# Rework of the output epilogue (bias, ReLU, residual) and of the closing steps of the four-group GNN layer

A Trainium2 kernel in raw Bass, reviewed for correctness before it was run.

## The reference

~~~python
import numpy as np
import jax
import jax.numpy as jnp
def _softmax(x, axis=-1):
    return jax.nn.softmax(x, axis=axis)
def _gelu(x):
    return jax.nn.gelu(x, approximate=True)
def _silu(x):
    return jax.nn.silu(x)
def _sigmoid(x):
    return jax.nn.sigmoid(x)
def _layernorm(x, axis=-1, eps=1e-05):
    m = jnp.mean(x, axis=axis, keepdims=True)
    v = jnp.var(x, axis=axis, keepdims=True)
    return (x - m) / jnp.sqrt(v + eps)
def _scatter_add(tgt, idx, src, axis=0):
    return tgt.at[idx].add(src)
def _segment_sum(src, seg, n):
    return jax.ops.segment_sum(src, seg, n)
kernel_name = 'mk_adj_preln_d1_adj_r2_4ea8b2'
def setup_inputs(seed: int=0):
    np.random.seed(seed)
    _w = jnp.asarray
    def _rec_inputs():
        import jax
        import jax.numpy as jnp
        _gk = jax.random.key(seed)
        x = -0.0002928 + 1 * jax.random.normal(jax.random.fold_in(_gk, 1), (8192, 128), jnp.float32)
        _w = (1.0 + jnp.arange(8192, dtype=jnp.float32)) ** (-0.5)
        _w = _w / _w.mean()
        _pij = jnp.clip(0.000488281 * _w[:, None] * _w[None, :], 0.0, 1.0)
        _a = jax.random.uniform(jax.random.fold_in(_gk, 2), (8192, 8192)) < _pij
        _a = jnp.logical_or(_a, jnp.eye(8192, dtype=bool))
        _af = _a.astype(jnp.float32)
        _af = _af * jax.random.uniform(jax.random.fold_in(_gk, 3), (8192, 8192), jnp.float32, 0.05, 1)
        adj = _af
        return (x, adj)
    x, adj = _rec_inputs()
    def _L0_gnn_setup():
        import jax, jax.numpy as jnp
        import numpy as np
        N, D_IN, D_OUT = (8192, 128, 128)
        key = jax.random.key(seed)
        k1, k2, k3, k4 = jax.random.split(key, 4)
        x = jax.random.normal(k1, (N, D_IN), dtype=jnp.float32)
        adj = jax.random.uniform(k2, (N, N), dtype=jnp.float32)
        W = jax.random.normal(k3, (D_IN, D_OUT), dtype=jnp.float32) / np.sqrt(D_IN)
        b = jax.random.normal(k4, (D_OUT,), dtype=jnp.float32) * 0.01
        return {'x': x, 'adj': adj, 'W': W, 'b': b}
    _L0_gnn_all = _L0_gnn_setup()
    _L0_gnn_in = {k: v for k, v in _L0_gnn_all.items() if k in ('W', 'b')}
    del _L0_gnn_all
    return {'x': x, 'adj': adj, 'L0_gnn_W': _L0_gnn_in['W'], 'L0_gnn_b': _L0_gnn_in['b']}
def reference(x, adj, L0_gnn_W, L0_gnn_b):
    import jax
    import jax.numpy as jnp
    def _L0_gnn_ref(x, adj, W, b):
        import jax, jax.numpy as jnp
        import numpy as np
        N, D_IN, D_OUT = (8192, 128, 128)
        support = jnp.matmul(x, W)
        out = jnp.matmul(adj, support) + b
        return jax.nn.relu(out)
    h = jnp.maximum(_layernorm(x, axis=-1), 0.0)
    x = x + _L0_gnn_ref(h, adj, L0_gnn_W, L0_gnn_b)
    return x
_drawn_inputs = setup_inputs
def setup_inputs(seed=0):
    import zlib
    import numpy as np
    out = dict(_drawn_inputs(seed))
    spreads = {}
    factors = {'L0_gnn_b': 8.0}
    for name, (base, spread) in spreads.items():
        noise = np.random.default_rng([zlib.crc32(name.encode()), seed]).standard_normal(out[name].shape)
        drawn = base * np.exp(spread * noise) if base else spread * noise
        out[name] = jnp.asarray(drawn.astype(out[name].dtype))
    for name, factor in factors.items():
        out[name] = (out[name] * factor).astype(out[name].dtype)
    return out
~~~

## The kernel before

This version passed the check below.

~~~python
from contextlib import ExitStack
import concourse.bass as bass
from concourse import mybir
P = 128
BANK = 512
N = 8192
TILES = N // P
COL_BLOCKS = N // BANK
PSUM_BANKS = 8
WIDTHS = [6, 2, 6, 2]
DEPTHS = [1, 3, 1, 3]
FIRST_BLOCK = [0, 6, 8, 14]
FIRST_BANK = [0, 6, 0, 6]
STEPS = [-(-TILES // d) for d in DEPTHS]
FIRST_STEP = [sum(STEPS[:g]) for g in range(len(WIDTHS))]
ALL_STEPS = sum(STEPS)
LAST = ALL_STEPS - 1
RAW_SLOTS, HIGH_SLOTS, LOW_SLOTS = 4, 3, 2
WIDEST = max(w * d for w, d in zip(WIDTHS, DEPTHS)) * BANK
OPENING = [1, 1, 2, 2]
BATCHES = [(0, 1), (1, 4)] + [(t, t + 4) for t in range(4, TILES, 4)]
X_SLOTS = 4
Z_SLOTS = 2
DRAIN_AT = [3, 6, 8, 11, 13, 16]
PROJECT_AFTER, RELU_AFTER, STORE_AFTER = 1, 4, 9
OUT_SLOTS = 2
EPS = 1e-5
ALU = mybir.AluOpType
ACT = mybir.ActivationFunctionType
AXIS = mybir.AxisListType
F32 = mybir.dt.float32
F32R = mybir.dt.float32r
def group_of(t):
    return max(g for g in range(len(WIDTHS)) if FIRST_STEP[g] <= t)
def depth_of(t):
    g = group_of(t)
    return min(DEPTHS[g], TILES - (t - FIRST_STEP[g]) * DEPTHS[g])
def x_slot(j):
    return max(j - 1, 0) % X_SLOTS
def drained_at(t, after):
    for g in range(len(WIDTHS) - 1):
        for c in range(WIDTHS[g]):
            if FIRST_STEP[g + 1] + DRAIN_AT[c] + after == t:
                return FIRST_BLOCK[g] + c
    return None
def bank_of(n):
    g = max(g for g in range(len(WIDTHS)) if FIRST_BLOCK[g] <= n)
    return FIRST_BANK[g] + n - FIRST_BLOCK[g]
def gnn_layer(nc, x_rows, x_blocks, adj_groups, W, b, out_blocks):
    with ExitStack() as ctx:
        def sb(name, shape, dt=F32):
            return ctx.enter_context(nc.sbuf_tensor(name, shape, dt))
        def sem(name):
            return ctx.enter_context(nc.semaphore(name))
        raw = sb("raw", [P, RAW_SLOTS, WIDEST])
        high = sb("high", [P, HIGH_SLOTS, WIDEST], F32R)
        low = sb("low", [P, LOW_SLOTS, WIDEST], F32R)
        h_high = sb("h_high", [P, TILES, P], F32R)
        h_low = sb("h_low", [P, TILES, P], F32R)
        x_sb = sb("x_sb", [P, X_SLOTS, BANK])
        z_sb = sb("z_sb", [P, Z_SLOTS, BANK])
        squares = sb("squares", [P, 4, P])
        neg_sum = sb("neg_sum", [P, TILES])
        neg_mean = sb("neg_mean", [P, TILES])
        sum_squares = sb("sum_squares", [P, TILES])
        var_eps = sb("var_eps", [P, TILES])
        minus_half = sb("minus_half", [P, TILES])
        rstd = sb("rstd", [P, TILES])
        W_sb = sb("W_sb", [P, P])
        W_high = sb("W_high", [P, P], F32R)
        W_low = sb("W_low", [P, P], F32R)
        bias = sb("bias", [P, 1])
        sum_high = sb("sum_high", [P, OUT_SLOTS, BANK], F32R)
        sum_low = sb("sum_low", [P, OUT_SLOTS, BANK], F32R)
        relu_out = sb("relu_out", [P, OUT_SLOTS, BANK])
        banks = ctx.enter_context(nc.psum_tensor("banks", [P, PSUM_BANKS, BANK], F32))
        raw_landed = [sem(f"raw_landed{s}") for s in range(RAW_SLOTS)]
        opening_landed = [sem(f"opening_landed{i}") for i in range(len(OPENING))]
        closing_landed = [sem(f"closing_landed{c}") for c in range(WIDTHS[-1])]
        x_landed = [sem(f"x_landed{s}") for s in range(X_SLOTS)]
        x_first_landed = sem("x_first_landed")
        res_landed = [sem(f"res_landed{s}") for s in range(X_SLOTS)]
        params_landed = sem("params_landed")
        constants_ready = sem("constants_ready")
        summed = sem("summed")
        mean_ready = sem("mean_ready")
        squared = sem("squared")
        var_ready = sem("var_ready")
        rstd_ready = sem("rstd_ready")
        z_ready = sem("z_ready")
        h_high_ready = sem("h_high_ready")
        h_low_ready = sem("h_low_ready")
        W_high_ready = sem("W_high_ready")
        W_low_ready = sem("W_low_ready")
        opening_high = sem("opening_high")
        opening_low = sem("opening_low")
        closing_high = sem("closing_high")
        closing_low = sem("closing_low")
        high_ready = sem("high_ready")
        low_ready = sem("low_ready")
        high_used = sem("high_used")
        products_done = sem("products_done")
        closing_products = sem("closing_products")
        sum_high_ready = sem("sum_high_ready")
        sum_low_ready = sem("sum_low_ready")
        projected = sem("projected")
        relu_ready = sem("relu_ready")
        output_ready = sem("output_ready")
        stored = [sem(f"stored{s}") for s in range(X_SLOTS)]
        block = ctx.enter_context(nc.Block())
        def columns(t):
            g = group_of(t)
            return WIDTHS[g] * depth_of(t) * BANK
        def landed(t):
            return 16 * len([s for s in range(1, t + 1) if s % RAW_SLOTS == t % RAW_SLOTS])
        def x_landed_count(j):
            return 16 * len([i for i in range(1, j + 1) if x_slot(i) == x_slot(j)])
        @block.sync
        def _(sp):
            def load_x(j):
                if j > X_SLOTS:
                    sp.wait_ge(z_ready, BATCHES[j - X_SLOTS][1])
                first, end = BATCHES[j]
                at = first % 4
                into = x_sb[:, x_slot(j), at * P:(at + end - first) * P]
                sp.dma_start(into, x_rows[:, first * P:end * P]) \
                  .then_inc(x_first_landed if j == 0 else x_landed[x_slot(j)], 16)
            def load_residual(n):
                if n < X_SLOTS:
                    sp.wait_ge(z_ready, TILES)
                else:
                    sp.wait_ge(stored[n % X_SLOTS], 16 * (n // X_SLOTS))
                sp.dma_start(x_sb[:, n % X_SLOTS, :], x_blocks[n]).then_inc(res_landed[n % X_SLOTS], 16)
            def store(n):
                sp.wait_ge(output_ready, n + 1)
                sp.dma_start(out_blocks[n], x_sb[:, n % X_SLOTS, :]).then_inc(stored[n % X_SLOTS], 16)
            load_x(0)
            start = 0
            for i, width in enumerate(OPENING):
                cols = slice(start * BANK, (start + width) * BANK)
                sp.dma_start(raw[:, 0, cols], adj_groups[0][0][:, cols]).then_inc(opening_landed[i], 16)
                start += width
                if i == 0:
                    load_x(1)
                if i == 1:
                    load_x(2)
                if i == 2:
                    load_x(3)
            sp.dma_start(W_sb[:, :], W).then_inc(params_landed, 16)
            sp.dma_start(bias[:, :], b).then_inc(params_landed, 16)
            for t in range(1, ALL_STEPS):
                g = group_of(t)
                s = t - FIRST_STEP[g]
                if g == 0 and s % 4 == 1 and s // 4 + 4 < len(BATCHES):
                    load_x(s // 4 + 4)
                if t >= RAW_SLOTS:
                    sp.wait_ge(low_ready, t - RAW_SLOTS + 1)
                if t == LAST:
                    half = columns(t) // WIDTHS[g]
                    for c in range(WIDTHS[g]):
                        cols = slice(c * half, (c + 1) * half)
                        sp.dma_start(raw[:, t % RAW_SLOTS, cols], adj_groups[g][s][:, cols]) \
                          .then_inc(closing_landed[c], 16)
                else:
                    sp.dma_start(raw[:, t % RAW_SLOTS, 0:columns(t)], adj_groups[g][s]) \
                      .then_inc(raw_landed[t % RAW_SLOTS], 16)
                n = drained_at(t, 0)
                if n is not None:
                    load_residual(n)
                n = drained_at(t, STORE_AFTER)
                if n is not None:
                    store(n)
            for t in range(ALL_STEPS, ALL_STEPS + STORE_AFTER):
                n = drained_at(t, STORE_AFTER)
                if n is not None:
                    store(n)
            for n in range(FIRST_BLOCK[-1], COL_BLOCKS):
                load_residual(n)
            for n in range(FIRST_BLOCK[-1], COL_BLOCKS):
                store(n)
            for s in range(X_SLOTS):
                sp.wait_ge(stored[s], 16 * (COL_BLOCKS // X_SLOTS))
        @block.gpsimd
        def _(pool):
            nc.gpsimd.memset(minus_half[:, :], -0.5).then_inc(constants_ready, 1)
            pool.wait_ge(constants_ready, 1)
            for j, (first, end) in enumerate(BATCHES):
                pool.wait_ge(var_ready, j + 1)
                nc.gpsimd.tensor_tensor(rstd[:, first:end], var_eps[:, first:end],
                                        minus_half[:, first:end], ALU.pow).then_inc(rstd_ready, 1)
                pool.wait_ge(rstd_ready, j + 1)
                if j >= 3:
                    pool.wait_ge(h_low_ready, BATCHES[j - Z_SLOTS][1])
                for t in range(first, end):
                    cols = slice(t % 4 * P, t % 4 * P + P)
                    nc.gpsimd.tensor_scalar(z_sb[:, x_slot(j) % Z_SLOTS, cols],
                                            x_sb[:, x_slot(j), cols],
                                            neg_mean[:, t:t + 1], rstd[:, t:t + 1],
                                            ALU.add, ALU.mult).then_inc(z_ready, 1)
        @block.scalar
        def _(act):
            def square(j, tiles):
                act.wait_ge(mean_ready, j + 1)
                for t in tiles:
                    cols = slice(t % 4 * P, t % 4 * P + P)
                    if t >= 4:
                        act.wait_ge(squared, t - 3)
                    nc.scalar.activation(squares[:, t % 4, :], x_sb[:, x_slot(j), cols], ACT.Square,
                                         bias=neg_mean[:, t:t + 1],
                                         accum_out=sum_squares[:, t:t + 1]).then_inc(squared, 1)
            def rectify(j):
                first, end = BATCHES[j]
                act.wait_ge(z_ready, end)
                at = first % 4
                nc.scalar.activation(h_high[:, first:end, :],
                                     z_sb[:, x_slot(j) % Z_SLOTS, at * P:(at + end - first) * P]
                                     .rearrange("p (t d) -> p t d", d=P),
                                     ACT.Relu).then_inc(h_high_ready, 1)
            def opening(i):
                start = sum(OPENING[:i])
                cols = slice(start * BANK, (start + OPENING[i]) * BANK)
                act.wait_ge(opening_landed[i], 16)
                nc.scalar.activation(high[:, 0, cols], raw[:, 0, cols], ACT.Copy).then_inc(opening_high, 1)
            def sum_to_high(n):
                if n >= OUT_SLOTS:
                    act.wait_ge(projected, n - OUT_SLOTS + 1)
                nc.scalar.activation(sum_high[:, n % OUT_SLOTS, :], banks[:, bank_of(n), :],
                                     ACT.Copy).then_inc(sum_high_ready, 1)
            def relu(n):
                act.wait_ge(projected, n + 1)
                if n >= OUT_SLOTS:
                    act.wait_ge(output_ready, n - OUT_SLOTS + 1)
                nc.scalar.activation(relu_out[:, n % OUT_SLOTS, :], banks[:, bank_of(n), :], ACT.Relu,
                                     bias=bias[:, 0:1]).then_inc(relu_ready, 1)
            square(0, range(0, 1))
            opening(0)
            rectify(0)
            opening(1)
            square(1, range(1, 4))
            opening(2)
            rectify(1)
            opening(3)
            act.wait_ge(params_landed, 32)
            nc.scalar.activation(W_high[:, :], W_sb[:, :], ACT.Copy).then_inc(W_high_ready, 1)
            square(2, range(4, 8))
            for t in range(1, ALL_STEPS):
                g = group_of(t)
                s = t - FIRST_STEP[g]
                if t >= HIGH_SLOTS:
                    act.wait_ge(low_ready, t - HIGH_SLOTS + 1)
                    act.wait_ge(high_used, t - HIGH_SLOTS + 1)
                if t == LAST:
                    half = columns(t) // WIDTHS[g]
                    for c in range(WIDTHS[g]):
                        cols = slice(c * half, (c + 1) * half)
                        act.wait_ge(closing_landed[c], 16)
                        nc.scalar.activation(high[:, t % HIGH_SLOTS, cols], raw[:, t % RAW_SLOTS, cols],
                                             ACT.Copy).then_inc(closing_high, 1)
                else:
                    act.wait_ge(raw_landed[t % RAW_SLOTS], landed(t))
                    nc.scalar.activation(high[:, t % HIGH_SLOTS, 0:columns(t)],
                                         raw[:, t % RAW_SLOTS, 0:columns(t)],
                                         ACT.Copy).then_inc(high_ready, 1)
                if g == 0:
                    j = t // 4 + 3
                    if t % 4 == 1 and j < len(BATCHES):
                        square(j, range(BATCHES[j][0], BATCHES[j][0] + 2))
                    if t % 4 == 2:
                        if j < len(BATCHES):
                            square(j, range(BATCHES[j][0] + 2, BATCHES[j][1]))
                        if j - 1 < len(BATCHES):
                            rectify(j - 1)
                n = drained_at(t, 0)
                if n is not None:
                    act.wait_ge(products_done, FIRST_STEP[group_of(t)])
                    sum_to_high(n)
                n = drained_at(t, RELU_AFTER)
                if n is not None:
                    relu(n)
            for c in range(WIDTHS[-1]):
                act.wait_ge(closing_products, c + 1)
                sum_to_high(FIRST_BLOCK[-1] + c)
            for c in range(WIDTHS[-1]):
                relu(FIRST_BLOCK[-1] + c)
        @block.vector
        def _(dve):
            def mean(j):
                first, end = BATCHES[j]
                at = first % 4
                if j == 0:
                    dve.wait_ge(x_first_landed, 16)
                else:
                    dve.wait_ge(x_landed[x_slot(j)], x_landed_count(j))
                nc.vector.tensor_reduce(neg_sum[:, first:end],
                                        x_sb[:, x_slot(j), at * P:(at + end - first) * P]
                                        .rearrange("p (t d) -> p t d", d=P),
                                        AXIS.X, ALU.add, negate=True).then_inc(summed, 1)
                dve.wait_ge(summed, j + 1)
                nc.vector.tensor_scalar(neg_mean[:, first:end], neg_sum[:, first:end], 1.0 / P, None,
                                        ALU.mult).then_inc(mean_ready, 1)
            def variance(j):
                first, end = BATCHES[j]
                dve.wait_ge(squared, end)
                nc.vector.tensor_scalar(var_eps[:, first:end], sum_squares[:, first:end], 1.0 / P, EPS,
                                        ALU.mult, ALU.add).then_inc(var_ready, 1)
            def rectified_low(j):
                first, end = BATCHES[j]
                at = first % 4
                dve.wait_ge(h_high_ready, j + 1)
                nc.vector.scalar_tensor_tensor(h_low[:, first:end, :],
                                               z_sb[:, x_slot(j) % Z_SLOTS, at * P:(at + end - first) * P]
                                               .rearrange("p (t d) -> p t d", d=P),
                                               0.0, h_high[:, first:end, :].bitcast(F32),
                                               ALU.max, ALU.subtract).then_inc(h_low_ready, end - first)
            def opening(i):
                start = sum(OPENING[:i])
                cols = slice(start * BANK, (start + OPENING[i]) * BANK)
                dve.wait_ge(opening_high, i + 1)
                last = nc.vector.tensor_tensor(low[:, 0, cols], raw[:, 0, cols],
                                               high[:, 0, cols].bitcast(F32), ALU.subtract)
                last.then_inc(opening_low if i < len(OPENING) - 1 else low_ready, 1)
            def sum_to_low(n):
                dve.wait_ge(sum_high_ready, n + 1)
                nc.vector.tensor_tensor(sum_low[:, n % OUT_SLOTS, :], banks[:, bank_of(n), :],
                                        sum_high[:, n % OUT_SLOTS, :].bitcast(F32),
                                        ALU.subtract).then_inc(sum_low_ready, 1)
            def add_x(n):
                dve.wait_ge(relu_ready, n + 1)
                dve.wait_ge(res_landed[n % X_SLOTS], 16 * (n // X_SLOTS + 1))
                nc.vector.tensor_tensor(x_sb[:, n % X_SLOTS, :], x_sb[:, n % X_SLOTS, :],
                                        relu_out[:, n % OUT_SLOTS, :], ALU.add).then_inc(output_ready, 1)
            mean(0)
            variance(0)
            rectified_low(0)
            opening(0)
            mean(1)
            opening(1)
            variance(1)
            mean(2)
            opening(2)
            rectified_low(1)
            opening(3)
            variance(2)
            mean(3)
            dve.wait_ge(W_high_ready, 1)
            nc.vector.tensor_tensor(W_low[:, :], W_sb[:, :], W_high[:, :].bitcast(F32),
                                    ALU.subtract).then_inc(W_low_ready, 1)
            for t in range(1, ALL_STEPS):
                g = group_of(t)
                if t >= LOW_SLOTS:
                    dve.wait_ge(products_done, t - LOW_SLOTS + 1)
                if t == LAST:
                    half = columns(t) // WIDTHS[g]
                    for c in range(WIDTHS[g]):
                        cols = slice(c * half, (c + 1) * half)
                        dve.wait_ge(closing_high, c + 1)
                        nc.vector.tensor_tensor(low[:, t % LOW_SLOTS, cols], raw[:, t % RAW_SLOTS, cols],
                                                high[:, t % HIGH_SLOTS, cols].bitcast(F32),
                                                ALU.subtract).then_inc(closing_low, 1)
                else:
                    dve.wait_ge(high_ready, t)
                    nc.vector.tensor_tensor(low[:, t % LOW_SLOTS, 0:columns(t)],
                                            raw[:, t % RAW_SLOTS, 0:columns(t)],
                                            high[:, t % HIGH_SLOTS, 0:columns(t)].bitcast(F32),
                                            ALU.subtract).then_inc(low_ready, 1)
                if g == 0:
                    j = t // 4 + 3
                    if t % 4 == 0 and j < len(BATCHES):
                        mean(j)
                    if t % 4 == 2:
                        if j < len(BATCHES):
                            variance(j)
                        if j - 1 < len(BATCHES):
                            rectified_low(j - 1)
                n = drained_at(t, 0)
                if n is not None:
                    sum_to_low(n)
                n = drained_at(t, RELU_AFTER)
                if n is not None:
                    add_x(n)
            for c in range(WIDTHS[-1]):
                sum_to_low(FIRST_BLOCK[-1] + c)
            for c in range(WIDTHS[-1]):
                add_x(FIRST_BLOCK[-1] + c)
        @block.tensor
        def _(pe):
            def product(t, c, k, h, tile, slot, start=False, stop=False):
                g = group_of(t)
                at = (c * depth_of(t) + k) * BANK
                return nc.tensor.matmul(banks[:, FIRST_BANK[g] + c, :],
                                        h[:, (t - FIRST_STEP[g]) * DEPTHS[g] + k, :],
                                        tile[:, slot, at:at + BANK], start=start, stop=stop)
            def h_is_there(t, sem_of, counts_tiles):
                if group_of(t) > 0:
                    return
                j = max(j for j in range(len(BATCHES)) if BATCHES[j][0] <= t)
                if t == BATCHES[j][0]:
                    pe.wait_ge(sem_of, BATCHES[j][1] if counts_tiles else j + 1)
            def project(n):
                slot = n % OUT_SLOTS
                out = banks[:, bank_of(n), :]
                if n == 0:
                    pe.wait_ge(W_low_ready, 1)
                pe.wait_ge(sum_low_ready, n + 1)
                nc.tensor.matmul(out, W_high[:, :], sum_high[:, slot, :], start=True, stop=False)
                nc.tensor.matmul(out, W_low[:, :], sum_high[:, slot, :], start=False, stop=False)
                nc.tensor.matmul(out, W_high[:, :], sum_low[:, slot, :], start=False, stop=True) \
                  .then_inc(projected, 1)
            h_is_there(0, h_high_ready, False)
            for i in range(len(OPENING)):
                pe.wait_ge(opening_high, i + 1)
                if i == 0:
                    pe.wait_ge(h_low_ready, 1)
                for c in range(sum(OPENING[:i]), sum(OPENING[:i + 1])):
                    product(0, c, 0, h_high, high, 0, start=True)
                    last = product(0, c, 0, h_low, high, 0)
            last.then_inc(high_used, 1)
            for i in range(len(OPENING)):
                if i < len(OPENING) - 1:
                    pe.wait_ge(opening_low, i + 1)
                else:
                    pe.wait_ge(low_ready, 1)
                for c in range(sum(OPENING[:i]), sum(OPENING[:i + 1])):
                    last = product(0, c, 0, h_high, low, 0)
            last.then_inc(products_done, 1)
            for t in range(1, LAST):
                g = group_of(t)
                s = t - FIRST_STEP[g]
                order = [(c, k) for k in range(depth_of(t)) for c in range(WIDTHS[g])]
                opens, closes = s == 0, s == STEPS[g] - 1
                pe.wait_ge(high_ready, t)
                h_is_there(t, h_high_ready, False)
                if opens and g >= 2:
                    pe.wait_ge(relu_ready, FIRST_BLOCK[g - 1])
                for c, k in order:
                    product(t, c, k, h_high, high, t % HIGH_SLOTS, start=opens and k == 0)
                h_is_there(t, h_low_ready, True)
                for c, k in order:
                    last = product(t, c, k, h_low, high, t % HIGH_SLOTS)
                last.then_inc(high_used, 1)
                pe.wait_ge(low_ready, t + 1)
                for c, k in order:
                    last = product(t, c, k, h_high, low, t % LOW_SLOTS, stop=closes and k == depth_of(t) - 1)
                last.then_inc(products_done, 1)
                n = drained_at(t, PROJECT_AFTER)
                if n is not None:
                    project(n)
            t = LAST
            g = group_of(t)
            for c in range(WIDTHS[g]):
                pe.wait_ge(closing_high, c + 1)
                for k in range(depth_of(t)):
                    product(t, c, k, h_high, high, t % HIGH_SLOTS)
                    product(t, c, k, h_low, high, t % HIGH_SLOTS)
                pe.wait_ge(closing_low, c + 1)
                for k in range(depth_of(t)):
                    last = product(t, c, k, h_high, low, t % LOW_SLOTS, stop=k == depth_of(t) - 1)
                last.then_inc(closing_products, 1)
            for c in range(WIDTHS[g]):
                project(FIRST_BLOCK[g] + c)
def kernel(x, adj, L0_gnn_W, L0_gnn_b):
    import numpy as np
    import concourse.bacc as bacc
    from concourse.bass_utils import run_bass_kernel_spmd
    nc = bacc.Bacc("TRN2", target_bir_lowering=False, num_devices=1)
    x, adj = np.asarray(x), np.asarray(adj)
    arrays = {
        "x_rows": np.ascontiguousarray(x.reshape(TILES, P, P).transpose(1, 0, 2)).reshape(P, TILES * P),
        "x_blocks": np.ascontiguousarray(x.T.reshape(P, COL_BLOCKS, BANK).transpose(1, 0, 2)),
        "W": np.ascontiguousarray(L0_gnn_W),
        "b": np.ascontiguousarray(L0_gnn_b).reshape(P, 1),
    }
    for g, (first, width, depth) in enumerate(zip(FIRST_BLOCK, WIDTHS, DEPTHS)):
        rows = adj[first * BANK:(first + width) * BANK].reshape(width, BANK, TILES, P)
        for part, k0, k1, deep in (("", 0, TILES // depth * depth, depth), ("_end", TILES // depth * depth, TILES, 1)):
            if k1 > k0:
                tiles = rows[:, :, k0:k1].reshape(width, BANK, (k1 - k0) // deep, deep, P)
                arrays[f"adj{g}{part}"] = np.ascontiguousarray(tiles.transpose(2, 4, 0, 3, 1)) \
                    .reshape((k1 - k0) // deep, P, width * deep * BANK)
    ap = {name: nc.dram_tensor(name, a.shape, F32, kind="ExternalInput").ap() for name, a in arrays.items()}
    out = nc.dram_tensor("out_blocks", (COL_BLOCKS, P, BANK), F32, kind="ExternalOutput").ap()
    adj_groups = [[ap[f"adj{g}{part}"][s] for part in ("", "_end") if f"adj{g}{part}" in arrays
                   for s in range(arrays[f"adj{g}{part}"].shape[0])] for g in range(len(WIDTHS))]
    gnn_layer(nc, ap["x_rows"], ap["x_blocks"], adj_groups, ap["W"], ap["b"], out)
    result = run_bass_kernel_spmd(nc, [arrays], core_ids=[0]).results[0]["out_blocks"]
    return np.ascontiguousarray(result.transpose(0, 2, 1)).reshape(N, P)
~~~

## The change

The change takes the ReLU pass off the Scalar engine by using relu(p + b) + x = max(p, -b) + (x + b). GpSimd adds the bias to each residual block once it has landed, and one Vector instruction then finishes the block straight from PSUM. At the end, the last two steps run block by block so that block 14 can drain while block 15 is still accumulating. Block 15 is projected in plain fp32 in two halves through free banks, and its two halves are stored from two queues, which shortens the tail.

~~~diff
--- before.py
+++ after.py
@@ -21,11 +21,12 @@
 BATCHES = [(0, 1), (1, 4)] + [(t, t + 4) for t in range(4, TILES, 4)]
 X_SLOTS = 4
 Z_SLOTS = 2
 DRAIN_AT = [3, 6, 8, 11, 13, 16]
-PROJECT_AFTER, RELU_AFTER, STORE_AFTER = 1, 4, 9
+PROJECT_AFTER, FINISH_AFTER, STORE_AFTER = 1, 4, 9
 OUT_SLOTS = 2
 EPS = 1e-5
+HALF = BANK // 2
 ALU = mybir.AluOpType
 ACT = mybir.ActivationFunctionType
 AXIS = mybir.AxisListType
 F32 = mybir.dt.float32
@@ -71,9 +72,10 @@
         W_low = sb("W_low", [P, P], F32R)
         bias = sb("bias", [P, 1])
         sum_high = sb("sum_high", [P, OUT_SLOTS, BANK], F32R)
         sum_low = sb("sum_low", [P, OUT_SLOTS, BANK], F32R)
-        relu_out = sb("relu_out", [P, OUT_SLOTS, BANK])
+        neg_bias = sb("neg_bias", [P, 1])
+        last_sum = sb("last_sum", [P, BANK])
         banks = ctx.enter_context(nc.psum_tensor("banks", [P, PSUM_BANKS, BANK], F32))
         raw_landed = [sem(f"raw_landed{s}") for s in range(RAW_SLOTS)]
         opening_landed = [sem(f"opening_landed{i}") for i in range(len(OPENING))]
         closing_landed = [sem(f"closing_landed{c}") for c in range(WIDTHS[-1])]
@@ -103,9 +105,12 @@
         closing_products = sem("closing_products")
         sum_high_ready = sem("sum_high_ready")
         sum_low_ready = sem("sum_low_ready")
         projected = sem("projected")
-        relu_ready = sem("relu_ready")
+        neg_bias_ready = sem("neg_bias_ready")
+        x_biased = sem("x_biased")
+        last_sum_ready = sem("last_sum_ready")
+        last_projected = sem("last_projected")
         output_ready = sem("output_ready")
         stored = [sem(f"stored{s}") for s in range(X_SLOTS)]
         block = ctx.enter_context(nc.Block())
         def columns(t):
@@ -175,12 +180,15 @@
                 if n is not None:
                     store(n)
             for n in range(FIRST_BLOCK[-1], COL_BLOCKS):
                 load_residual(n)
-            for n in range(FIRST_BLOCK[-1], COL_BLOCKS):
+            for n in range(FIRST_BLOCK[-1], COL_BLOCKS - 1):
                 store(n)
+            n = COL_BLOCKS - 1
+            sp.wait_ge(output_ready, n + 1)
+            sp.dma_start(out_blocks[n][:, 0:HALF], x_sb[:, n % X_SLOTS, 0:HALF]).then_inc(stored[n % X_SLOTS], 16)
             for s in range(X_SLOTS):
-                sp.wait_ge(stored[s], 16 * (COL_BLOCKS // X_SLOTS))
+                sp.wait_ge(stored[s], 16 * (COL_BLOCKS // X_SLOTS + (s == n % X_SLOTS)))
         @block.gpsimd
         def _(pool):
             nc.gpsimd.memset(minus_half[:, :], -0.5).then_inc(constants_ready, 1)
             pool.wait_ge(constants_ready, 1)
@@ -196,8 +204,14 @@
                     nc.gpsimd.tensor_scalar(z_sb[:, x_slot(j) % Z_SLOTS, cols],
                                             x_sb[:, x_slot(j), cols],
                                             neg_mean[:, t:t + 1], rstd[:, t:t + 1],
                                             ALU.add, ALU.mult).then_inc(z_ready, 1)
+            pool.wait_ge(params_landed, 32)
+            nc.gpsimd.tensor_scalar(neg_bias[:, :], bias[:, :], -1.0, None, ALU.mult).then_inc(neg_bias_ready, 1)
+            for n in range(COL_BLOCKS):
+                pool.wait_ge(res_landed[n % X_SLOTS], 16 * (n // X_SLOTS + 1))
+                nc.gpsimd.tensor_scalar(x_sb[:, n % X_SLOTS, :], x_sb[:, n % X_SLOTS, :], bias[:, 0:1], None,
+                                        ALU.add).then_inc(x_biased, 1)
         @block.scalar
         def _(act):
             def square(j, tiles):
                 act.wait_ge(mean_ready, j + 1)
@@ -225,14 +239,8 @@
                 if n >= OUT_SLOTS:
                     act.wait_ge(projected, n - OUT_SLOTS + 1)
                 nc.scalar.activation(sum_high[:, n % OUT_SLOTS, :], banks[:, bank_of(n), :],
                                      ACT.Copy).then_inc(sum_high_ready, 1)
-            def relu(n):
-                act.wait_ge(projected, n + 1)
-                if n >= OUT_SLOTS:
-                    act.wait_ge(output_ready, n - OUT_SLOTS + 1)
-                nc.scalar.activation(relu_out[:, n % OUT_SLOTS, :], banks[:, bank_of(n), :], ACT.Relu,
-                                     bias=bias[:, 0:1]).then_inc(relu_ready, 1)
             square(0, range(0, 1))
             opening(0)
             rectify(0)
             opening(1)
@@ -273,16 +281,19 @@
                 n = drained_at(t, 0)
                 if n is not None:
                     act.wait_ge(products_done, FIRST_STEP[group_of(t)])
                     sum_to_high(n)
-                n = drained_at(t, RELU_AFTER)
-                if n is not None:
-                    relu(n)
-            for c in range(WIDTHS[-1]):
-                act.wait_ge(closing_products, c + 1)
-                sum_to_high(FIRST_BLOCK[-1] + c)
-            for c in range(WIDTHS[-1]):
-                relu(FIRST_BLOCK[-1] + c)
+            n = COL_BLOCKS - 1
+            act.wait_ge(closing_products, 1)
+            sum_to_high(n - 1)
+            act.wait_ge(closing_products, 2)
+            for half in range(2):
+                cols = slice(half * HALF, (half + 1) * HALF)
+                nc.scalar.activation(last_sum[:, cols], banks[:, bank_of(n), cols],
+                                     ACT.Copy).then_inc(last_sum_ready, 1)
+            act.wait_ge(output_ready, n + 2)
+            act.dma_start(out_blocks[n][:, HALF:BANK], x_sb[:, n % X_SLOTS, HALF:BANK]) \
+               .then_inc(stored[n % X_SLOTS], 16)
         @block.vector
         def _(dve):
             def mean(j):
                 first, end = BATCHES[j]
@@ -323,13 +334,21 @@
                 dve.wait_ge(sum_high_ready, n + 1)
                 nc.vector.tensor_tensor(sum_low[:, n % OUT_SLOTS, :], banks[:, bank_of(n), :],
                                         sum_high[:, n % OUT_SLOTS, :].bitcast(F32),
                                         ALU.subtract).then_inc(sum_low_ready, 1)
-            def add_x(n):
-                dve.wait_ge(relu_ready, n + 1)
-                dve.wait_ge(res_landed[n % X_SLOTS], 16 * (n // X_SLOTS + 1))
-                nc.vector.tensor_tensor(x_sb[:, n % X_SLOTS, :], x_sb[:, n % X_SLOTS, :],
-                                        relu_out[:, n % OUT_SLOTS, :], ALU.add).then_inc(output_ready, 1)
+            def finish(n):
+                dve.wait_ge(x_biased, n + 1)
+                dve.wait_ge(projected, n + 1)
+                nc.vector.scalar_tensor_tensor(x_sb[:, n % X_SLOTS, :], banks[:, bank_of(n), :], neg_bias[:, 0:1],
+                                               x_sb[:, n % X_SLOTS, :], ALU.max, ALU.add) \
+                  .then_inc(output_ready, 1)
+            def finish_last(half):
+                n = COL_BLOCKS - 1
+                cols = slice(half * HALF, (half + 1) * HALF)
+                dve.wait_ge(last_projected, half + 1)
+                nc.vector.scalar_tensor_tensor(x_sb[:, n % X_SLOTS, cols], banks[:, half, 0:HALF],
+                                               neg_bias[:, 0:1], x_sb[:, n % X_SLOTS, cols],
+                                               ALU.max, ALU.add).then_inc(output_ready, 1)
             mean(0)
             variance(0)
             rectified_low(0)
             opening(0)
@@ -374,15 +393,19 @@
                             rectified_low(j - 1)
                 n = drained_at(t, 0)
                 if n is not None:
                     sum_to_low(n)
-                n = drained_at(t, RELU_AFTER)
-                if n is not None:
-                    add_x(n)
-            for c in range(WIDTHS[-1]):
-                sum_to_low(FIRST_BLOCK[-1] + c)
-            for c in range(WIDTHS[-1]):
-                add_x(FIRST_BLOCK[-1] + c)
+                n = drained_at(t, FINISH_AFTER)
+                if n is not None:
+                    if n == 0:
+                        dve.wait_ge(neg_bias_ready, 1)
+                    finish(n)
+            n = COL_BLOCKS - 1
+            sum_to_low(n - 1)
+            finish(n - 1)
+            dve.wait_ge(x_biased, n + 1)
+            finish_last(0)
+            finish_last(1)
         @block.tensor
         def _(pe):
             def product(t, c, k, h, tile, slot, start=False, stop=False):
                 g = group_of(t)
@@ -422,17 +445,17 @@
                     pe.wait_ge(low_ready, 1)
                 for c in range(sum(OPENING[:i]), sum(OPENING[:i + 1])):
                     last = product(0, c, 0, h_high, low, 0)
             last.then_inc(products_done, 1)
-            for t in range(1, LAST):
+            for t in range(1, LAST - 1):
                 g = group_of(t)
                 s = t - FIRST_STEP[g]
                 order = [(c, k) for k in range(depth_of(t)) for c in range(WIDTHS[g])]
                 opens, closes = s == 0, s == STEPS[g] - 1
                 pe.wait_ge(high_ready, t)
                 h_is_there(t, h_high_ready, False)
                 if opens and g >= 2:
-                    pe.wait_ge(relu_ready, FIRST_BLOCK[g - 1])
+                    pe.wait_ge(output_ready, FIRST_BLOCK[g - 1])
                 for c, k in order:
                     product(t, c, k, h_high, high, t % HIGH_SLOTS, start=opens and k == 0)
                 h_is_there(t, h_low_ready, True)
                 for c, k in order:
@@ -444,21 +467,24 @@
                 last.then_inc(products_done, 1)
                 n = drained_at(t, PROJECT_AFTER)
                 if n is not None:
                     project(n)
-            t = LAST
-            g = group_of(t)
-            for c in range(WIDTHS[g]):
-                pe.wait_ge(closing_high, c + 1)
-                for k in range(depth_of(t)):
-                    product(t, c, k, h_high, high, t % HIGH_SLOTS)
-                    product(t, c, k, h_low, high, t % HIGH_SLOTS)
-                pe.wait_ge(closing_low, c + 1)
-                for k in range(depth_of(t)):
-                    last = product(t, c, k, h_high, low, t % LOW_SLOTS, stop=k == depth_of(t) - 1)
+            for c in range(WIDTHS[-1]):
+                for t in (LAST - 1, LAST):
+                    pe.wait_ge(closing_high if t == LAST else high_ready, c + 1 if t == LAST else t)
+                    for h in (h_high, h_low):
+                        for k in range(depth_of(t)):
+                            product(t, c, k, h, high, t % HIGH_SLOTS)
+                    pe.wait_ge(closing_low if t == LAST else low_ready, c + 1 if t == LAST else t + 1)
+                    for k in range(depth_of(t)):
+                        last = product(t, c, k, h_high, low, t % LOW_SLOTS, stop=t == LAST and k == depth_of(t) - 1)
                 last.then_inc(closing_products, 1)
-            for c in range(WIDTHS[g]):
-                project(FIRST_BLOCK[g] + c)
+            project(COL_BLOCKS - 2)
+            pe.wait_ge(output_ready, FIRST_BLOCK[-1])
+            for half in range(2):
+                pe.wait_ge(last_sum_ready, half + 1)
+                nc.tensor.matmul(banks[:, half, 0:HALF], W_sb[:, :], last_sum[:, half * HALF:(half + 1) * HALF],
+                                 start=True, stop=True).then_inc(last_projected, 1)
 def kernel(x, adj, L0_gnn_W, L0_gnn_b):
     import numpy as np
     import concourse.bacc as bacc
     from concourse.bass_utils import run_bass_kernel_spmd
~~~

## The check

The check is the build for the chip, then a run in the instruction-level simulator with its race detector on. The run must end, and the outputs must be finite and agree with the reference within bounds. The ways it can end:

A. it passes
B. a data race: two accesses to the same memory (SBUF, PSUM or DRAM) that nothing orders, a PSUM bank conflict among them
C. a semaphore race: a wait that different increments can meet, or an increment or clear that is not ordered with a wait and can change what the wait sees
D. deadlock or hang: instructions wait on each other for ever, whether the build finds the cycle, the simulator stops, or the run times out
E. NaN or inf turns up in an output or on the way
F. wrong values: finite, but they differ from the reference by more than the check allows
G. a read of memory that was never written or still holds another tile's data, or an access out of bounds
H. the build refuses the kernel: no space, an operand or instruction that the hardware rules do not allow, or a check of the builder such as low-precision accumulation
I. the chip stops the program with an error

## The review, before the run

Constants: `STEPS` is [64, 22, 64, 22], `FIRST_STEP` is [0, 64, 86, 150] and `LAST` is 171. Step 170 has depth 3 and step 171 has depth 1.

**Closing loop counts.** The main PE loop now ends at t=169, so `products_done` and `high_used` both stop at 170.
- The largest waits are DVE at t=171 (`products_done` >= 170) and ACT at t=171 (`high_used` >= 169). Both are met.
- `high_ready` reaches 170 and `low_ready` reaches 171, exactly what PE asks for at t=170.
- `closing_high` and `closing_low` reach 2.
- `project(13)` falls at t=167, still inside the shortened loop.

**Slots in the closing loop.** Steps 170 and 171 use `high` slots 2 and 0 and `low` slots 0 and 1. Nothing later overwrites them, so returning to step 170 for c=1 is safe. `stop` is set only at step 171, and no new `start` clears a partial sum.

**`x_sb` chain.**
- The load is gated by `stored`, GpSimd waits on `res_landed`, and DVE waits on `x_biased`.
- The store waits on `output_ready`, and the next load waits on `stored` again.
- `load_residual(n)` always follows `store(n-4)` in SP order. For example, load 4 is at 77 and store 0 at 76; load 12 is at 163 and store 8 at 162.
- DVE no longer waits on `res_landed` itself, but `x_biased` carries that order.
- The first four residual loads wait for `z_ready` 64, after the last normalisation read.

**Deadlock.** `finish(n)` at drain step d+4 needs SP step d and PE step d+1. `store(n)` at SP step d+9 needs DVE step d+4. At t=170 DVE raises `low_ready` before `finish(13)`, so PE is not held in a circle.

**`output_ready`.** `finish` gives 15 increments and the two halves make 16 and 17. SP waits for 16 and ACT for `n + 2` = 17. PE's bank reuse waits of 6 and 8 mean that blocks 0–5 and 6–7 have been read.

**PSUM.**
- The last projection writes banks 0 and 1, last used by blocks 8 and 9. `pe.wait_ge(output_ready, FIRST_BLOCK[-1])` waits for 14, so DVE has finished them. ACT's reads come earlier in the same chain.
- ACT reads bank 7 only after `closing_products` 2.
- While ACT drains bank 6, PE writes bank 7.
- `finish_last(0)` reads bank 0 while PE may write bank 1. These are separate banks, as the PSUM page of the Trainium skill requires.

**`last_sum` and `W_sb`.** Each half is guarded by `last_sum_ready`. PE's read of `W_sb` is ordered through `W_low_ready`. Both operands are plain F32, and 256 columns fit one bank.

**Bias.** GpSimd waits for `params_landed` 32. DVE waits for `neg_bias_ready` before `finish(0)`, and program order covers the later blocks.

**Operands.** `scalar_tensor_tensor` has one PSUM tensor, one SBUF tensor and a [P,1] scalar, all from partition 0. GpSimd touches SBUF only.

**Numerics.** max(p, -b) + (x + b) equals relu(p + b) + x apart from fp32 rounding. Unsplit fp32 for block 15 does not lose accuracy.

**Space.** `relu_out` frees 4 KiB per partition, against about 2 KiB added. Three more semaphores leave the count below the 256 on the core, of which some are reserved.

**Least trusted place.** The split final store has SP and ACT each add 16 to `stored[3]`, unordered with each other.
- Blocks 3, 7 and 11 give 48 and the two halves bring it to 80. The wait is `16 * (COL_BLOCKS // X_SLOTS + (s == n % X_SLOTS))` = 80 for s=3, so every increment is needed.
- The earlier wait for 48 precedes both halves through `res_landed`, `x_biased` and `output_ready`.
- The halves interleave row by row in DRAM but share no byte. Only a detector that compared bounding ranges would object.
- DVE writes columns 256–511 of `x_sb` while SP reads 0–255, which is also disjoint.

Chances: A 88%, B 4%, C 3%, D 1%, E 0.5%, F 1%, G 0.5%, H 1.5%, I 0.5%.

Forecast: A

## The result

The version passed the check.

## An earlier try

An earlier version of this change failed with a data race:

~~~text
PsumBankConflict: PSUM bank conflict (core 0): PE WRITE(banks) and the earlier Activation READ(banks) both use PSUM bank 7, partitions 0-31, and nothing orders them: the earlier instruction is Activation instruction #274 and engine PE is only synchronized with Activation instructions through #273. Two engines may not access one 2048-byte PSUM bank within the same 32-partition quadrant at the same time, reads included and whether or not their bytes overlap (here partitions 0-127 on Activation and 0-127 on PE): the bank is one single-ported RAM per partition and the hardware does not arbitrate. On trn2 the NEFF runs to completion and NRT reports TRAINIUM_NC_ERROR_TYPE_PSUM_COLLISION (NRT_EXEC_COMPLETED_WITH_ERR, code 1004), a colliding read can return corrupted data and a colliding Activation or DVE write is mostly dropped; measured for every pairing of a PE write, an Activation read or write and a DVE read or write in one block, clean across quadrants and across banks. Order the two with a semaphore wait, or put them on different banks. (neuron-cc's scheduler fences such pairs, in a pass concourse does not run; Tile serializes the accesses to each PSUM bank.)
[cut]
~~~

From that version to this one:

~~~diff
--- before.py
+++ after.py
@@ -286,11 +286,10 @@
             act.wait_ge(closing_products, 1)
             sum_to_high(n - 1)
             act.wait_ge(closing_products, 2)
-            nc.scalar.activation(last_sum[:, 0:HALF], banks[:, bank_of(n), 0:HALF],
-                                 ACT.Copy).then_inc(last_sum_ready, 1)
-            act.wait_ge(closing_products, 3)
-            nc.scalar.activation(last_sum[:, HALF:HALF + P], banks[:, bank_of(n), HALF:HALF + P],
-                                 ACT.Copy).then_inc(last_sum_ready, 1)
+            for half in range(2):
+                cols = slice(half * HALF, (half + 1) * HALF)
+                nc.scalar.activation(last_sum[:, cols], banks[:, bank_of(n), cols],
+                                     ACT.Copy).then_inc(last_sum_ready, 1)
             act.wait_ge(output_ready, n + 2)
             act.dma_start(out_blocks[n][:, HALF:BANK], x_sb[:, n % X_SLOTS, HALF:BANK]) \
                .then_inc(stored[n % X_SLOTS], 16)
@@ -403,9 +402,6 @@
             n = COL_BLOCKS - 1
             sum_to_low(n - 1)
             finish(n - 1)
-            dve.wait_ge(closing_products, 3)
-            nc.vector.tensor_copy(last_sum[:, HALF + P:BANK], banks[:, bank_of(n), HALF + P:BANK]) \
-              .then_inc(last_sum_ready, 1)
             dve.wait_ge(x_biased, n + 1)
             finish_last(0)
             finish_last(1)
@@ -472,33 +468,22 @@
                 n = drained_at(t, PROJECT_AFTER)
                 if n is not None:
                     project(n)
-            def close(c, at, end):
+            for c in range(WIDTHS[-1]):
                 for t in (LAST - 1, LAST):
                     pe.wait_ge(closing_high if t == LAST else high_ready, c + 1 if t == LAST else t)
                     for h in (h_high, h_low):
                         for k in range(depth_of(t)):
-                            part(t, c, k, h, high, t % HIGH_SLOTS, at, end)
+                            product(t, c, k, h, high, t % HIGH_SLOTS)
                     pe.wait_ge(closing_low if t == LAST else low_ready, c + 1 if t == LAST else t + 1)
                     for k in range(depth_of(t)):
-                        last = part(t, c, k, h_high, low, t % LOW_SLOTS, at, end)
+                        last = product(t, c, k, h_high, low, t % LOW_SLOTS, stop=t == LAST and k == depth_of(t) - 1)
                 last.then_inc(closing_products, 1)
-            def part(t, c, k, h, tile, slot, at, end):
-                col = (c * depth_of(t) + k) * BANK
-                return nc.tensor.matmul(banks[:, FIRST_BANK[-1] + c, at:end],
-                                        h[:, (t - FIRST_STEP[-1]) * DEPTHS[-1] + k, :],
-                                        tile[:, slot, col + at:col + end], start=False,
-                                        stop=at > 0 or (t == LAST and tile is low), skip_group_check=at > 0)
-            def project_last(half):
-                pe.wait_ge(last_sum_ready, 1 + 2 * half)
+            project(COL_BLOCKS - 2)
+            pe.wait_ge(output_ready, FIRST_BLOCK[-1])
+            for half in range(2):
+                pe.wait_ge(last_sum_ready, half + 1)
                 nc.tensor.matmul(banks[:, half, 0:HALF], W_sb[:, :], last_sum[:, half * HALF:(half + 1) * HALF],
                                  start=True, stop=True).then_inc(last_projected, 1)
-            close(0, 0, BANK)
-            close(1, 0, HALF)
-            project(COL_BLOCKS - 2)
-            close(1, HALF, BANK)
-            pe.wait_ge(output_ready, FIRST_BLOCK[-1])
-            project_last(0)
-            project_last(1)
 def kernel(x, adj, L0_gnn_W, L0_gnn_b):
     import numpy as np
     import concourse.bacc as bacc
~~~

## Why

**Bank 7.** The earlier try shows what breaks here. It raised `closing_products` to 2 after `close(1, 0, HALF)`. Scalar then read columns 0–255 of bank 7, and after `project(COL_BLOCKS - 2)` PE ran `close(1, HALF, BANK)` into the same bank.

Nothing PE waited on came after that read. `project` carries Scalar's work only as far as `sum_to_high(n - 1)`, through `sum_low_ready`. The tool reported that PE and Scalar "both use PSUM bank 7, partitions 0-31, and nothing orders them", and that it counts "whether or not their bytes overlap". Disjoint columns were no defence.

In this version `product(...)` fills the whole bank, and `closing_products` reaches 2 only after the last write to bank 7. Scalar waits with `act.wait_ge(closing_products, 2)`, and PE never writes bank 7 again.

The earlier code also let Scalar and Vector read bank 7 after the same count of 3. The same rule forbids that pair, though no report above names it. Here only Scalar reads block 15's sum.

**Banks 0 and 1.** The halves go to `banks[:, half, 0:HALF]`, so `finish_last(0)` reads bank 0 while PE may write bank 1. Both halves in one bank would repeat the conflict, because PE's second matmul waits only for `last_sum_ready` (not run).

Older reads of these banks are covered by `pe.wait_ge(output_ready, FIRST_BLOCK[-1])`. They are covered a second time: Vector issues `finish(8)` and `finish(9)` at t=157 and t=160, before the step-171 instructions that raise `closing_low`, on which PE has already waited.

**Bank 6.** PE rewrites it in `project(14)` only after `sum_low_ready` 15, which follows both engines' reads. Vector reads the result after `projected` 15.

**Closing operands.** The loop returns to step 170 for the second block. Steps 170 and 171 hold `high` slots 2 and 0 and `low` slots 0 and 1, and no later step refills them. `high_ready` ends at 170 and `low_ready` at 171, the values waited for. `products_done` and `high_used` end at 170, against largest waits of 170 and 169.

**Residual blocks.** GpSimd waits on `res_landed` and raises `x_biased`; Vector waits on `x_biased`, raises `output_ready`, and the store follows. Without the `x_biased` wait, Vector's in-place update would be unordered with GpSimd's (not run).

**Final store.** SP waits for `output_ready` 16 and reads columns 0–255 while Vector may write 256–511. Scalar waits for 17. A Scalar wait of 16 would let its store read columns that Vector is still writing (not run).

`stored[3]` receives 48 from blocks 3, 7 and 11, then 16 from each half, 80 in all, and SP waits for 80. The old value of 64 could be met with part of a half still in flight (not run). The Trainium skill's page "DMA: Bandwidth & Descriptors" says a partial count does not tell which bytes have landed when two DMAs share a semaphore.

**Values.** max(p, -b) + (x + b) equals relu(p + b) + x up to rounding. With the sign of `neg_bias` wrong, an element could be off by up to 2|b| (not run).

**Not settled.** No run removes a single wait, the margin of the value check is not shown, and no timing is shown. The fix replaced several pieces of the tail at once, and the earlier report is cut.

## On a chip

No chip run is shown, so the speed of the new tail and the accuracy of the unsplit fp32 projection on silicon stay open. The PSUM page of the Trainium skill says colliding accesses raise an error and can return wrong data. By the code's semaphores, the bank orderings traced above do not depend on simulator timing.

## The review in hindsight

The forecast was right. The deciding steps were the closing-loop counts and the line "ACT reads bank 7 only after `closing_products` 2", together with the separate banks for the two projected halves.

One real thinness lies there. The line gives the order from PE's writes to Scalar's read, but does not say that PE has no later write to bank 7. That second half is where the earlier try failed. It could be read from the code: the block loop is finished, and what follows writes only banks 6, 0 and 1.

The review put its least trust in the split final store and `stored[3]`. The numbers it gave, 48 and then 80, hold. The PSUM hand-over in the tail deserved that place at least as much.

It also credited the wait for `output_ready` 14 with freeing banks 0 and 1. That is true, but `closing_low` already implies it, since Vector runs `finish(8)` and `finish(9)` before step 171.

## What to carry to other kernels

When a tail is split so that one engine drains part of a PSUM bank while PE fills the rest, check order by bank and quadrant, not by columns; the earlier try failed with disjoint columns. For every early "done" count, look forward as well as back: list the producer's later writes to that bank and find the wait that holds each one. When two DMAs share a semaphore at the end, add up every increment and wait for the full total.
